# Transformer block with causal attention, shared feed-forward and routed experts

A Trainium2 kernel in raw Bass, and a series of changes to it. Each change is traced through the code, then its result is given.

For each of eight batches the kernel works through four head groups of 50 steps, each step a "num" or a "den" score tile that PE writes into a three-slot ring in `scores`. Queries and keys are split into three bf16 parts, sent through `scratch` in DRAM, and stacked as six product terms in `stack`. The exponentials of "num" tiles go to `probs`, which PE multiplies with `v_sb` into `y_ps`. Projections, transposes, feed-forward and experts share the PSUM tile `side` at the steps listed in `SIDE` and at `BRANCH`, with DVE reading each tile. Counting semaphores between SP, Pool, ACT, PE and DVE order everything, with thresholds computed from batch, group and step.

## The inputs

The reference program's inputs, by name, type and shape:

~~~text
L0_attn_x: float32 [8, 1024, 256]
L0_attn_Wqkv: float32 [256, 768]
L0_attn_Wout: float32 [256, 256]
L0_attn_bout: float32 [256]
L0_ffn_Ws1: float32 [256, 128]
L0_ffn_Ws2: float32 [128, 256]
L0_ffn_W1: float32 [8, 256, 128]
L0_ffn_W2: float32 [8, 128, 256]
L0_ffn_Wr: float32 [256, 8]
~~~

## The kernel

This version passes the check below. Parts that the changes do not touch are left out, as marked.

~~~python
import concourse.bass as bass
from concourse import mybir
from contextlib import ExitStack
import numpy as np
F32 = mybir.dt.float32
BF16 = mybir.dt.bfloat16
I32 = mybir.dt.int32
ALU = mybir.AluOpType
ACT = mybir.ActivationFunctionType
AXIS_X = mybir.AxisListType.X
B, C, D = 8, 1024, 256
H, DH = 16, 16
HG = 4
G = H // HG
P = 128
NB = C // P
KC = D // P
E, F = 8, 128
HALF = C // 2
PARTS, TERMS = 3, 6
ROWS = TERMS * DH
EPS = 1e-5
SCALE = 1.0 / DH ** 0.5
RING = 3
Q_TERMS = (0, 0, 0, 1, 1, 2)
K_TERMS = (0, 1, 2, 0, 1, 0)
FILLS = 2 * 2 * TERMS
CHUNKS = [
    [(0, 0, 0, 512, 512), (1, 0, 1, 512, 512)],
    [(0, 0, 2, 512, 512), (1, 0, 3, 512, 512)],
    [(0, 0, 4, 512, 512), (1, 0, 7, 896, 128), (1, 128, 5, 640, 384)],
    [(0, 0, 0, 0, 512), (1, 0, 6, 768, 256), (1, 256, 2, 256, 256)],
    [(0, 0, 1, 128, 384), (0, 384, 3, 384, 128)],
]
DIAGONALS = {2: [(0, 2, 512), (640, 1, 0)], 3: [(0, 2, 512), (768, 1, 0)], 4: [(0, 2, 384)]}
MASKS = {c: len(d) * HG for c, d in DIAGONALS.items()}
MASKS_UNIT = sum(MASKS.values())
def unit_steps():
    steps, dens = [], [("den", j, i) for j in range(HG) for i in range(NB)]
    for c, count in zip(range(5), (7, 7, 6, 6, 6)):
        steps += [("num", c, j) for j in (range(HG) if c < 4 else range(0, HG, 2))]
        steps += [dens.pop(0) for _ in range(count)]
    return steps
STEPS = unit_steps()
NSTEP = len(STEPS)
LAST_STEP = {c: max(s for s, x in enumerate(STEPS) if x[:2] == ("num", c)) for c in range(5)}
FIRST_DEN = next(s for s, x in enumerate(STEPS) if x[0] == "den")
PIECES = [(0, 0), (0, 1), (1, 0), (1, 1), (2, 0), (2, 1), (2, 2), (3, 1), (3, 0), (3, 2), (4, 0), (4, 1)]
PV_STEPS = [
    (6, 11, 21, 22, 30, 32, 34, 39, 42, 43, 47, 49),
    (8, 10, 16, 22, 32, 33, 36, 39, 42, 43, 47, 49),
    (8, 10, 16, 20, 30, 32, 34, 39, 42, 43, 47, 49),
    (7, 10, 17, 20, 30, 32, 37, 39, 42, 43, 47, 49),
]
PV_AT = [dict(zip(steps, PIECES)) for steps in PV_STEPS]
CHUNK_END = [(0, 1), (1, 1), (2, 2), (3, 2), (4, 1)]
Y_FIRST, Y_LAST = [(0, 0), (3, 0)], [(3, 1), (4, 1)]
TAKE_Y = [42, 41, 40, 41]
LOW_LAG = 3
RECIPROCALS = 27
SIDE = [
    {0: ("v", 0), 4: ("v", 1), 9: ("qk", 0), 13: ("v", 2), 16: ("qk", 1), 19: ("qk", 2), 26: ("qk", 3),
     28: ("v", 3)},
    {0: ("qk", 0), 7: ("qk", 1), 11: ("qk", 2), 18: ("qk", 3), 24: ("norm", 0), 26: ("norm", 1),
     28: ("acc", 0), 29: ("acc", 1), 35: ("acc", 2), 38: ("acc", 3)},
    {0: ("qk", 0), 5: ("t2", 0), 7: ("qk", 1), 8: ("t2", 1), 11: ("qk", 2), 15: ("t2", 2), 17: ("qk", 3),
     19: ("t2", 3), 24: ("route", 0), 25: ("route", 1), 28: ("norm", 0), 31: ("norm", 1), 35: ("acc", 0),
     37: ("acc", 1), 39: ("route", 2), 41: ("acc", 2), 44: ("acc", 3)},
    {0: ("xt", 0), 3: ("xt", 1), 5: ("xt", 2), 8: ("xt", 3), 11: ("qk", 0), 16: ("ffn", 0), 18: ("qk", 1),
     21: ("ffn", 1), 23: ("qk", 2), 28: ("ffn", 2), 31: ("qk", 3), 34: ("ffn", 3), 36: ("ffn", 4),
     38: ("ffn", 5), 41: ("ffn", 6), 45: ("ffn", 7)},
]
IN_TWO = {("v", 0), ("v", 1), ("v", 2), ("v", 3), ("qk", 0), ("qk", 2)}
FFN = [("up", 0), ("up", 1), ("down", 0), ("up", 2), ("down", 1), ("up", 3), ("down", 2), ("down", 3)]
PAIR_OF = {1: 1, 2: 0}
LAST_TILES = [("route", 0), ("ffn", 0), ("ffn", 1), ("route", 1), ("ffn", 2), ("ffn", 3), ("route", 2),
              ("ffn", 4), ("ffn", 5), ("ffn", 6), ("ffn", 7)]
TILES = {"v": 4, "xt": 4, "qk": 4 * G, "norm": 4, "acc": 8, "t2": 4, "route": 3, "ffn": 8, "gen": 12 * E}
STATS2 = (1, 44)
STATS1 = {(1, 47): 0, (2, 7): 1, (2, 11): 2, (2, 14): 3, (2, 48): 4}
COPY = (1, 44)
GAP = (2, 36)
BRANCH = (3, 10)
def runs(kind, g, first, last):
    if first and (kind in ("t2", "route", "ffn") or kind in ("norm", "acc") and PAIR_OF[g] == 1):
        return False
    return not (last and (kind == "xt" or kind == "qk" and g == G - 1))
def block(nc, x, w_qkv, w_out, b_out, ws1, ws2, w1, w2, wr, cos_in, sin_in, out):
    x_v = x.rearrange("b (n p) d -> b p n d", p=P)
    out_v = out.rearrange("b (n p) d -> b p n d", p=P)
    scratch = nc.dram_tensor("qk_parts", (2, PARTS, 2, DH * HG, C), BF16, kind="Internal").ap()
    with ExitStack() as ctx:
        def sb(name, shape, dt=F32):
            return ctx.enter_context(nc.sbuf_tensor(name, shape, dt))
        def ps(name, shape):
            return ctx.enter_context(nc.psum_tensor(name, shape, F32))
        def sem(name):
            return ctx.enter_context(nc.semaphore(name))
# ... lines 99 to 116 left out
        bias = sb("bias", [P, D])
        ident = sb("ident", [P, P])
        ones = sb("ones", [P, P])
        parts = sb("parts", [P, 2, PARTS, HALF], BF16)
        rest = sb("rest", [P, HALF])
        raw = sb("raw", [P, HALF])
        rot = sb("rot", [P, HALF])
        den = sb("den", [P, 2, NB, HG])
        rden = sb("rden", [P, NB, 2, HG])
        spread = [rest[:, :], rot[:, :]]
        stats = sb("stats", [P, NB, 6])
        mean_var = sb("mean_var", [P, 2, NB, 2])
        rstd = sb("rstd", [P, 2, NB])
        root = [sb(f"root{i}", [P, NB]) for i in range(3)]
        xn2t = sb("xn2t", [P, KC, C])
        hidden = sb("hidden", [P, 2 * P])
        hidden2 = sb("hidden2", [P, 2, 2 * P])
        logits_t = sb("logits_t", [P, 2 * P])
        logits = sb("logits", [P, NB, E])
# ... lines 136 to 147 left out
        side = ps("side", [P, HALF])[:, :]
        loaded = sem("loaded")
        tables_loaded = sem("tables_loaded")
        more_loaded = sem("more_loaded")
        consts = sem("consts")
        weights_ready = sem("weights_ready")
        x_loaded = sem("x_loaded")
        plain_sent = sem("plain_sent")
        rot_sent = sem("rot_sent")
        stacked = [sem("stacked0"), sem("stacked1")]
        out_sent = sem("out_sent")
        scores_ready = sem("scores_ready")
        exp_done = sem("exp_done")
        masked = sem("masked")
        chunk_used = sem("chunk_used")
        y_ready = sem("y_ready")
        y_taken = sem("y_taken")
        spread_ready = sem("spread_ready")
        den_used = sem("den_used")
# ... lines 167 to 184 left out
        MORE_LOADS = 13
        held = {e: sem(f"held_{e}") for e in ("sp", "pool", "pe", "dve")}
        def at1(b, per, k):
            return b * per + k + 1
        def score_tile(n):
            return scores[:, n % RING, :]
        def bank(n):
            n %= 2 * RING
            return scores[:, n // 2, n % 2 * HALF:(n % 2 + 1) * HALF]
        def at(b, per, k):
            return b * per + k
        stage = probs[:, 0, 0, 0:KC * 2 * D].rearrange("p (k n) -> p k n", k=KC)
        @program.sync
        def _(sp):
# ... lines 199 to 203 left out
            sp.dma_start(w_v[:, :, :], w_qkv_v[:, :, 2 * D:3 * D]).then_inc(more_loaded, 16)
            wo_v = w_out.rearrange("(p a j d) n -> a j d p n", p=2, a=2, j=HG)
            for a in range(2):
                for j in range(HG):
                    sp.dma_start(w_o[32 * j + DH * a:32 * j + DH * (a + 1), :, :], wo_v[a, j]).then_inc(more_loaded, 16)
            sp.dma_start(bias[:, :], b_out.rearrange("(a n) -> a n", a=1).to_broadcast([P, D])).then_inc(more_loaded, 16)
            sp.dma_start(ws1_sb[:, :, :], ws1.rearrange("(k p) f -> p k f", p=P)).then_inc(more_loaded, 16)
            sp.dma_start(ws2_sb[:, :], ws2).then_inc(more_loaded, 16)
            sp.dma_start(wr_sb[:, :, 0:E], wr.rearrange("(k p) e -> p k e", p=P)).then_inc(more_loaded, 16)
            def send_parts(b, g, outs=None):
                parity = g % 2
                if not (isinstance(b, int) and b == 0 and g == 0):
                    sp.wait_ge(stacked[1 - parity], at(b, 2 * FILLS * 16, (g + parity) // 2 * FILLS * 16))
                    sp.sem_inc(held["sp"], 1)
                for half in range(2):
                    for kind, sent in ((0, plain_sent), (1, rot_sent)):
                        sp.wait_ge(low_ready, at(b, 16, 4 * g + 2 * half + kind + 1))
                        sp.sem_inc(held["sp"], 1)
                        sp.dma_start(scratch[kind, :, :, :, half * HALF:(half + 1) * HALF].rearrange("c s r t -> (s r) c t"),
                                     parts[:, kind, :, :]).then_inc(sent, 16)
                        if half == 1:
                            if kind == 0 and not (isinstance(b, int) and b == 0 and g < 2):
                                sp.wait_ge(scores_ready, at(b, G * NSTEP, (g - 1) * NSTEP))
                                sp.sem_inc(held["sp"], 1)
                            fill_stacks(b, g, kind, sent)
                    if outs is not None:
                        send_out(outs, half)
            def fill_stacks(b, g, kind, sent):
                parity = g % 2
                sp.wait_ge(sent, at(b, 8 * 16, 2 * 16 * (g + 1)))
                sp.sem_inc(held["sp"], 1)
                src = scratch[kind].rearrange("c s (d h) t -> c s d (h t)", h=HG)
                for a, terms in enumerate((Q_TERMS, K_TERMS)):
                    for term, part in enumerate(terms):
                        sp.dma_start(stack[term:ROWS:TERMS, parity, kind, a, :], src[part, a]).then_inc(stacked[parity], 16)
            def batch(b, first, last):
                for g in range(G):
                    if g < G - 1:
                        send_parts(b, g + 1)
                    elif not last:
                        send_parts(b + 1, 0, None if first else b - 1)
                    if g == 1 and not last:
                        sp.wait_ge(x_copied, at(b, 1, 1))
                        sp.sem_inc(held["sp"], 1)
                        sp.dma_start(x_in[:, :, :], x_v[b + 1]).then_inc(x_loaded, 16)
                if not first:
                    for pair in range(0 if last else 2, G):
                        send_out(b - 1, pair)
            def send_out(b, g):
                sp.wait_ge(out_ready, at(b, G, g + 1))
                sp.sem_inc(held["sp"], 1)
                sp.dma_start(out_v[b][:, 2 * g:2 * g + 2, :], x_mid[:, 2 * g:2 * g + 2, :]).then_inc(out_sent, 16)
            sp.sem_inc(out_sent, 1)
            send_parts(0, 0)
            batch(0, True, False)
            with sp.Fori(1, B - 1) as b:
                batch(b, False, False)
            batch(B - 1, False, True)
            sp.wait_ge(taken["gen"], at1(B - 1, TILES["gen"], TILES["gen"]))
            for g in range(G):
                send_out(B - 1, g)
            sp.wait_ge(out_sent, at1(B, 16 * G, 0))
        @program.gpsimd
        def _(pool):
# ... lines 268 to 294 left out
            def low_part(b, g, t):
# ... lines 296 to 299 left out
                nc.gpsimd.tensor_tensor(parts[:, t % 2, 2, :], rest[:, :], parts[:, t % 2, 1, :], ALU.subtract
                                        ).then_inc(low_ready, 1)
            def load_experts(b):
                pool.wait_ge(routed_ready, at(b, 1, 1))
# ... lines 304 to 315 left out
            def batch(b, first, last):
                for g in range(G):
                    for s in range(NSTEP):
                        if (g, s) == COPY:
                            if not first:
                                pool.wait_ge(x_acc_used, at(b, 1, 0))
                            else:
                                pool.wait_ge(x_loaded, 16)
                            nc.gpsimd.tensor_tensor(x_acc[:, :, :], x_in[:, :, :],
                                                    bias[:, :].unsqueeze(1).to_broadcast([P, NB, D]), ALU.add
                                                    ).then_inc(x_copied, 1)
                        for c in DIAGONALS:
                            if s == LAST_STEP[c] + 1:
                                mask(b, g, c)
                        kind, t = SIDE[g].get(s - LOW_LAG, ("none", 0))
                        if kind == "qk" and runs("qk", g, first, last):
                            b1, g1 = (b, g + 1) if g < G - 1 else (b + 1, 0)
                            low_part(b1, g1, t)
                        if (g, s) == BRANCH and not first:
                            load_experts(b - 1)
# ... lines 336 to 354 left out
            def batch(b, first):
                for g in range(G):
                    for s, step in enumerate(STEPS):
                        act_step(b, first, g, s, step)
                        if (g, s) == GAP and not first:
                            exp_gap(b - 1)
# ... lines 361 to 382 left out
            def exp_gap(b):
                act.wait_ge(gap_ready, at(b, 1, 1))
                nc.scalar.activation(gap_exp[:, :], gap[:, :], ACT.Exp).then_inc(gap_exped, 1)
# ... lines 386 to 390 left out
        def _(pe):
            pe.wait_ge(consts, 8)
            def scores_step(b, first, g, s, step):
                n = g * NSTEP + s
                if n >= RING:
                    pe.wait_ge(exp_done, at(b, G * NSTEP, n - RING + 1))
                elif not first:
                    user = max(m for m in range(G * NSTEP) if m % RING == n)
                    pe.wait_ge(exp_done, at(b - 1, G * NSTEP, user + 1))
                tile = score_tile(n)
                q, k = (stack[0:ROWS, g % 2, 0 if step[0] == "den" else 1, a, :].rearrange("p (h t) -> p h t", h=HG)
                        for a in (0, 1))
                if step[0] == "den":
                    _, j, i = step
                    for half in range(2):
                        mm = nc.tensor.matmul(tile[:, half * HALF:(half + 1) * HALF], q[:, j, i * P:(i + 1) * P],
                                              k[:, j, half * HALF:(half + 1) * HALF], start=True, stop=True)
                else:
                    _, c, j = step
                    for h in ((j,) if c < 4 else (j, j + 1)):
                        for bank, col, i, q0, n in CHUNKS[c]:
                            col += (bank + h - j) * HALF
                            mm = nc.tensor.matmul(tile[:, col:col + n], k[:, h, i * P:(i + 1) * P], q[:, h, q0:q0 + n],
                                                  start=True, stop=True)
                mm.then_inc(scores_ready, 1)
            def heads_step(b, first, g, s):
                piece = PV_AT[g][s]
                c = piece[0]
                bank, col, i, q0, n = CHUNKS[c][piece[1]]
                col += bank * HALF
                if piece in Y_FIRST and not (first and g == 0 and c == 0):
                    pe.wait_ge(y_taken, at(b, 2 * G, 2 * g + Y_FIRST.index(piece)))
                if g == 0:
                    pe.wait_ge(taken["v"], at(b, 4, i // 2 + 1))
                if c in MASKS:
                    done = sum(m for k, m in MASKS.items() if k <= c)
                    pe.wait_ge(masked, at(b, G * MASKS_UNIT, g * MASKS_UNIT + done))
                else:
                    pe.wait_ge(exp_done, at(b, G * NSTEP, g * NSTEP + LAST_STEP[c] + 1))
                o0 = q0 % HALF
                for j in range(HG):
                    h = g * HG + j
                    mm = nc.tensor.matmul(y_ps[32 * j:32 * j + 32, o0:o0 + n], v_sb[:, i, h, :, :],
                                          probs[:, (5 * g + c) % 2, j, col:col + n], start=piece in Y_FIRST, stop=piece in Y_LAST,
                                          tile_position=(0, 32 * j), skip_group_check=True)
                if piece in CHUNK_END:
                    mm.then_inc(chunk_used, 1)
                elif piece in Y_LAST:
                    mm.then_inc(y_ready, 1)
# ... lines 440 to 445 left out
            def xt_tile(b, t, side=side):
                pe.wait_ge(xn_ready, at(b, 4, t + 1))
                for k in range(KC):
                    for i in range(2):
                        mm = nc.tensor.transpose(side[:, (2 * k + i) * P:(2 * k + i + 1) * P], xn[:, t % 2, i, k * P:(k + 1) * P],
                                                 ident[:, :])
                mm.then_inc(full["xt"], 1)
            def qk_tile(b, g, t, k, side=side):
                half = t // 2
                if t % 2 == 0:
                    if t == 0 and k == 0 and g == 0:
                        pe.wait_ge(taken["xt"], at(b, 4, 4))
                    mm = nc.tensor.matmul(side, w_qk[:, k, g, :], xnt[:, k, half * HALF:(half + 1) * HALF],
                                          start=k == 0, stop=k == KC - 1)
                    if k == 0:
                        return
                else:
                    pe.wait_ge(low_ready, at(b, 16, 4 * g + t))
                    for i in range(PARTS):
                        mm = nc.tensor.matmul(side, swap[:, :], parts[:, 0, i, :], start=i == 0, stop=i == PARTS - 1)
                mm.then_inc(full["qk"], 1)
            def norm_tile(b, pair, t, side=side):
                pe.wait_ge(spread_ready, at(b, 4, 2 * pair + t + 1))
                for i in range(NB // 2):
                    mm = nc.tensor.transpose(side[:, i * P:(i + 1) * P], spread[t][:, i * P:(i + 1) * P], ident[:, :])
                mm.then_inc(full["norm"], 1)
            def acc_tile(b, pair, t, side=side):
                if t == 0:
                    pe.wait_ge(taken["norm"], at(b, 4, 2 * pair + 2))
                for i in range(2):
                    mm = nc.tensor.matmul(side[:, i * D:(i + 1) * D], y_sb[:, pair, (2 * t + i) * P:(2 * t + i + 1) * P],
                                          w_o[:, pair, :], start=True, stop=True)
                mm.then_inc(full["acc"], 1)
            def t2_tile(b, t, side=side):
                pe.wait_ge(xn2_ready, at(b, 4, t + 1))
                for k in range(KC):
                    for i in range(2):
                        mm = nc.tensor.transpose(side[:, (2 * k + i) * P:(2 * k + i + 1) * P], xn[:, t % 2, i, k * P:(k + 1) * P],
                                                 ident[:, :])
                mm.then_inc(full["t2"], 1)
            def route_tile(b, t, side=side):
                if t == 0:
                    pe.wait_ge(taken["t2"], at(b, 4, 4))
                    for k in range(KC):
                        for j in range(4):
# ... lines 491 to 493 left out
                elif t == 1:
                    pe.wait_ge(taken["route"], at(b, TILES["route"], 1))
                    for i in range(2):
                        mm = nc.tensor.transpose(side[:, i * P:(i + 1) * P], logits_t[:, i * P:(i + 1) * P], ident[:, :])
                else:
                    pe.wait_ge(weight_ready, at(b, 1, 1))
                    mm = nc.tensor.matmul(side[:, 0:NB], ones[:, :], weight[:, :], start=True, stop=True)
                mm.then_inc(full["route"], 1)
            def ffn_tile(b, t, side=side):
                what, pair = FFN[t]
                if what == "up":
                    for k in range(KC):
                        mm = nc.tensor.matmul(side[:, 0:2 * P], ws1_sb[:, k, :], xn2t[:, k, 2 * pair * P:2 * (pair + 1) * P],
                                              start=k == 0, stop=k == KC - 1)
                else:
                    pe.wait_ge(hidden_ready, at(b, 4, pair + 1))
                    for i in range(2):
                        mm = nc.tensor.matmul(side[:, i * D:(i + 1) * D], hidden2[:, pair % 2, i * P:(i + 1) * P], ws2_sb[:, :],
                                              start=True, stop=True)
                mm.then_inc(full["ffn"], 1)
            def experts(b):
                pe.wait_ge(routed_ready, at(b, 1, 1))
                pe.sem_inc(held["pe"], 1)
                count = pe.value_load(routed_i[0:1, 0:1], min_val=0, max_val=C)
                with pe.If(count > 0):
                    with pe.Fori(0, E) as e:
                        base = at1(b, TILES["gen"], 0) + e * 12
                        pe.wait_ge(expert_loaded, at(b, 32 * E, 32) + e * 32)
                        pe.sem_inc(held["pe"], 1)
                        for pair in range(4):
                            pe.wait_ge(gate_ready, at(b, 4 * E, pair + 1) + e * 4)
                            pe.wait_ge(taken["gen"], base + 3 * pair)
                            for i in range(2):
                                mm = nc.tensor.transpose(side[:, i * P:(i + 1) * P], gate[:, i * P:(i + 1) * P], ident[:, :])
                            mm.then_inc(full["gen"], 1)
                            pe.wait_ge(taken["gen"], base + (3 * pair + 1))
                            for k in range(KC):
                                mm = nc.tensor.matmul(side[:, 0:2 * P], w1_now[:, k, :], xn2t[:, k, 2 * pair * P:2 * (pair + 1) * P],
                                                      start=k == 0, stop=k == KC - 1)
                            mm.then_inc(full["gen"], 1)
                            pe.wait_ge(taken["gen"], base + (3 * pair + 2))
                            for i in range(2):
                                mm = nc.tensor.matmul(side[:, i * D:(i + 1) * D], hidden[:, i * P:(i + 1) * P], w2_now[:, :],
                                                      start=True, stop=True)
                            mm.then_inc(full["gen"], 1)
                with pe.Else():
                    pe.sem_inc(full["gen"], TILES["gen"])
            def tile_of(b, g, kind, t):
# ... lines 542 to 546 left out
                return (b if kind == "v" else b + 1 if kind == "xt" else b - 1), t
            def side_step(b, first, last, g, s, before):
                second = (s - 1) in SIDE[g] and SIDE[g][s - 1] in IN_TWO
                if not second and s not in SIDE[g]:
                    return before
                kind, t = SIDE[g][s - 1 if second else s]
                if not runs(kind, g, first, last):
                    return before
                bb, n = tile_of(b, g, kind, t)
                if not second:
                    for k0, b0, n0 in before:
                        pe.wait_ge(taken[k0], (at1 if k0 in ("ffn", "gen") else at)(b0, TILES[k0], n0 + 1))
                if kind == "v":
                    v_tile(bb, t, int(second))
                elif kind == "xt":
                    xt_tile(bb, t)
                elif kind == "qk":
                    qk_tile(bb, n // 4, t, int(second))
                elif kind == "norm":
                    norm_tile(bb, n // 2, t)
                elif kind == "acc":
                    acc_tile(bb, n // 4, t)
                elif kind == "t2":
                    t2_tile(bb, t)
                elif kind == "route":
                    route_tile(bb, t)
                else:
                    ffn_tile(bb, t)
                return [(kind, bb, n)]
            def batch(b, first, last):
                before = [("qk", b, 3)] + ([] if first else [("ffn", b - 2, TILES["ffn"] - 1)])
                for g in range(G):
                    parity = g % 2
                    pe.wait_ge(stacked[parity], at(b, 2 * FILLS * 16, (g // 2 + 1) * FILLS * 16))
                    for s, step in enumerate(STEPS):
                        scores_step(b, first, g, s, step)
                        if s in PV_AT[g]:
                            heads_step(b, first, g, s)
                        before = side_step(b, first, last, g, s, before)
                        if (g, s) == BRANCH and not first:
                            for k0, b0, n0 in before:
                                pe.wait_ge(taken[k0], at(b0, TILES[k0], n0 + 1))
                            experts(b - 1)
                            before = before + [("gen", b - 1, TILES["gen"] - 1)]
            for t in range(4):
                xt_tile(0, t, bank(t))
            pe.wait_ge(weights_ready, 1)
            for t in range(4):
                for k in range(KC if t % 2 == 0 else 1):
                    qk_tile(0, 0, t, k, bank(4 + t))
            pe.wait_ge(more_loaded, 16 * MORE_LOADS)
            batch(0, True, False)
            with pe.Fori(1, B - 1) as b:
                batch(b, False, False)
            batch(B - 1, False, True)
            last = B - 1
            for t in range(2):
                norm_tile(last, 1, t, bank(t))
            for t in range(4):
                acc_tile(last, 1, t, bank(2 + t))
            for t in range(4):
                t2_tile(last, t, bank(t))
            pe.wait_ge(taken["t2"], at(last, 4, 4))
            for n, (kind, t) in enumerate(LAST_TILES):
                if n >= 4:
                    k0, t0 = LAST_TILES[n - 4]
                    pe.wait_ge(taken[k0], (at1 if k0 == "ffn" else at)(last, TILES[k0], t0 + 1))
                (route_tile if kind == "route" else ffn_tile)(last, t, bank(n % 4))
            pe.wait_ge(taken["ffn"], at1(last - 1, TILES["ffn"], TILES["ffn"]))
            experts(last)
        @program.vector
        def _(dve):
            def settle():
                dve.drain()
# ... lines 621 to 635 left out
            def block_stats(src, t):
                for i in (2 * t, 2 * t + 1):
                    nc.vector.bn_stats(stats[:, i, :], src[:, i, :])
            def layernorm_stats(which):
                settle()
                for i in range(NB):
                    nc.vector.bn_aggr(mean_var[:, which, i, :], stats[:, i, :])
                settle()
                inverse_root(NB, mean_var[:, which, :, 1], rstd[:, which, :])
# ... lines 645 to 661 left out
            def xt_tile(b, t, side=side):
                dve.wait_ge(full["xt"], at(b, 4, t + 1))
                nc.vector.tensor_copy(xnt[:, :, 2 * t * P:(2 * t + 2) * P], side.rearrange("p (k n) -> p k n", k=KC)
                                      ).then_inc(taken["xt"], 1)
                if t < 2:
                    layernorm(x_in, 0, t + 2, xn_ready)
# ... lines 668 to 671 left out
            def middle(kind):
                settle()
                nc.vector.tensor_copy(parts[:, kind, 1, :], rest[:, :]).then_inc(middle_ready, 1)
            def qk_tile(b, g, t, very_first, side=side):
                half = t // 2
                cols = slice(half * HALF, (half + 1) * HALF)
                dve.wait_ge(full["qk"], at(b, 16, 4 * g + t + 1))
                if not (very_first and half == 0):
                    dve.wait_ge((plain_sent, rot_sent)[t % 2], at(b, 8 * 16, 16 * (2 * g + half)))
                if t % 2 == 0:
                    if not (very_first and t == 0):
                        dve.wait_ge(low_ready, at(b, 16, 4 * g + t))
                    nc.vector.tensor_copy(raw[:, :], side).then_inc(taken["qk"], 1)
                    dve.drain().then_inc(raw_ready, 1)
                    split(0, raw[:, :])
                    middle(0)
                else:
                    dve.wait_ge(low_ready, at(b, 16, 4 * g + t))
                    nc.vector.tensor_tensor(rest[:, :], side, sin_sb[:, cols], ALU.mult).then_inc(taken["qk"], 1)
                    settle()
                    nc.vector.tensor_tensor(rot[:, :], rot[:, :], rest[:, :], ALU.add)
                    settle()
                    split(1, rot[:, :])
                    middle(1)
            def reciprocals(b, g):
                dve.wait_ge(exp_done, at(b, G * NSTEP, (g + 1) * NSTEP))
                nc.vector.reciprocal(rden[:, :, g % 2, :], den[:, g % 2, :, :]).then_inc(den_used, 1)
                settle()
            def spread_reciprocals(lows):
                dve.wait_ge(low_ready, lows)
                for t in range(2):
                    blocks = slice((1 - t) * NB // 2, (2 - t) * NB // 2)
                    for a in range(2):
                        last = nc.vector.tensor_copy(
                            spread[t].rearrange("p (i h a r) -> p i h a r", h=HG, a=2, r=DH)[:, :, :, a, :],
                            rden[:, blocks, a, :].unsqueeze(3).to_broadcast([P, NB // 2, HG, DH]))
                    last.then_inc(spread_ready, 1)
            def take_y(b, g, t):
                if t == 0:
# ... lines 711 to 719 left out
            def norm_tile(b, pair, t, side=side):
                dve.wait_ge(full["norm"], at(b, 4, 2 * pair + t + 1))
                y = y_sb[:, pair, (1 - t) * HALF:(2 - t) * HALF]
                nc.vector.tensor_tensor(y, side, y, ALU.mult).then_inc(taken["norm"], 1)
            def acc_tile(b, pair, t, side=side):
                if pair == 0 and t == 0:
# ... lines 726 to 728 left out
                blocks = slice(2 * t, 2 * t + 2)
                dve.wait_ge(full["acc"], at(b, 8, 4 * pair + t + 1))
                src = side.rearrange("p (i d) -> p i d", i=2)
                into = x_mid if pair else x_acc
                nc.vector.tensor_tensor(into[:, blocks, :], src, x_acc[:, blocks, :], ALU.add).then_inc(taken["acc"], 1)
                if pair:
                    if t == 3:
# ... lines 736 to 739 left out
            def t2_tile(b, t, side=side):
                dve.wait_ge(full["t2"], at(b, 4, t + 1))
                nc.vector.tensor_copy(xn2t[:, :, 2 * t * P:(2 * t + 2) * P], side.rearrange("p (k n) -> p k n", k=KC)
                                      ).then_inc(taken["t2"], 1)
                if t < 2:
                    layernorm(x_mid, 1, t + 2, xn2_ready)
            def route_tile(b, t, side=side):
                dve.wait_ge(full["route"], at(b, TILES["route"], t + 1))
                if t == 0:
                    nc.vector.tensor_copy(logits_t[:, :], side[:, 0:2 * P]).then_inc(taken["route"], 1)
                elif t == 1:
                    nc.vector.tensor_copy(logits[:, :, :].rearrange("p (j i) e -> p i j e", i=2),
                                          side[:, 0:2 * P].rearrange("p (i j e) -> p i j e", i=2, j=4)[:, :, :, 0:E]
                                          ).then_inc(taken["route"], 1)
                else:
                    nc.vector.tensor_reduce(routed[:, :], side[0:1, 0:NB], AXIS_X, ALU.add).then_inc(taken["route"], 1)
                    settle()
                    nc.vector.tensor_copy(routed_i[:, :], routed[:, :]).then_inc(routed_ready, 1)
# ... lines 758 to 763 left out
            def route(b):
# ... lines 765 to 768 left out
                settle()
                nc.vector.tensor_scalar(weight[:, :], weight[:, :], 1.0, None, ALU.is_ge).then_inc(weight_ready, 1)
            def ffn_tile(b, t, side=side):
                what, pair = FFN[t]
                dve.wait_ge(full["ffn"], at(b, TILES["ffn"], t + 1))
                if what == "up":
                    h = hidden2[:, pair % 2, :]
                    nc.vector.tensor_scalar(h, side[:, 0:2 * P], 0.0, None, ALU.max).then_inc(taken["ffn"], 1)
                    settle()
                    nc.vector.tensor_tensor(h, h, h, ALU.mult).then_inc(hidden_ready, 1)
                else:
                    y = x_mid[:, 2 * pair:2 * pair + 2, :]
                    nc.vector.tensor_tensor(y, side.rearrange("p (i d) -> p i d", i=2), y, ALU.add
                                            ).then_inc(taken["ffn"], 1)
                    dve.drain().then_inc(out_ready, 1)
            def experts(b):
                dve.wait_ge(routed_ready, at(b, 1, 1))
                dve.sem_inc(held["dve"], 1)
                count = dve.value_load(routed_i[0:1, 0:1], min_val=0, max_val=C)
                with dve.If(count > 0):
                    for i in range(NB):
                        nc.vector.tensor_scalar(prob[:, i, :], logits[:, i, :], top[:, i, 0:1], weight[:, i:i + 1],
                                                ALU.is_equal, ALU.mult)
                    settle()
                    with dve.Fori(0, E) as e:
                        base = at(b, TILES["gen"], 0) + e * 12
                        for pair in range(4):
                            for i in range(2):
                                last = nc.vector.tensor_copy(gate[:, i * P:(i + 1) * P],
                                                             prob[:, 2 * pair + i, bass.ds(e, 1)].to_broadcast([P, P]))
                            last.then_inc(gate_ready, 1)
                            settle()
                            dve.wait_ge(full["gen"], base + (3 * pair + 1))
                            nc.vector.tensor_copy(gate[:, :], side[:, 0:2 * P]).then_inc(taken["gen"], 1)
                            settle()
                            dve.wait_ge(full["gen"], base + (3 * pair + 2))
                            nc.vector.scalar_tensor_tensor(hidden2[:, 0, :], side[:, 0:2 * P], 0.0, gate[:, :], ALU.max, ALU.mult)
                            settle()
                            nc.vector.tensor_tensor(hidden[:, :], hidden2[:, 0, :], hidden2[:, 0, :], ALU.mult
                                                    ).then_inc(taken["gen"], 1)
                            dve.wait_ge(full["gen"], base + (3 * pair + 3))
                            x = x_mid[:, 2 * pair:2 * pair + 2, :]
                            nc.vector.tensor_tensor(x, side.rearrange("p (i d) -> p i d", i=2), x, ALU.add
                                                    ).then_inc(taken["gen"], 1)
                            settle()
                with dve.Else():
                    dve.sem_inc(taken["gen"], TILES["gen"])
                    dve.sem_inc(gate_ready, 4 * E)
                settle()
            def batch(b, first, last):
                for g in range(G):
                    b0, g0 = (b, g - 1) if g else (b - 1, G - 1)
                    for s in range(NSTEP):
                        kind, t = SIDE[g].get(s, ("none", 0))
                        if not runs(kind, g, first, last):
                            kind = "none"
                        if kind == "norm" and t == 0:
                            if g == 2:
                                reciprocals(b0, g0)
                            spread_reciprocals(at(b, 16, 12 if g == 1 else 16))
                        if s == RECIPROCALS and g != 2 and not (first and g == 0):
                            reciprocals(b0, g0)
                        if (g, s) == STATS2 and not first:
                            layernorm_stats(1)
                            for t0 in range(2):
                                layernorm(x_mid, 1, t0, xn2_ready)
                        if (g, s) in STATS1 and not last:
                            t0 = STATS1[g, s]
                            if t0 == 0:
                                dve.wait_ge(x_loaded, at(b, 16, 32))
                            if t0 < 4:
                                block_stats(x_in, t0)
                            else:
                                layernorm_stats(0)
                                for t0 in range(2):
                                    layernorm(x_in, 0, t0, xn_ready)
                        if s == TAKE_Y[g]:
                            take_y(b, g, 0)
                        if kind == "v":
                            v_tile(b, first, t)
                        elif kind == "xt":
                            xt_tile(b + 1, t)
                        elif kind == "qk":
                            b1, g1 = (b, g + 1) if g < G - 1 else (b + 1, 0)
                            qk_tile(b1, g1, t, False)
                        elif kind == "norm":
                            norm_tile(b - PAIR_OF[g], PAIR_OF[g], t)
                        elif kind == "acc":
                            acc_tile(b - PAIR_OF[g], PAIR_OF[g], t)
                        elif kind == "t2":
                            t2_tile(b - 1, t)
                        elif kind == "route":
                            if t == 2:
                                route(b - 1)
                            route_tile(b - 1, t)
                        elif kind == "ffn":
                            ffn_tile(b - 1, t)
                        if (g, s) == BRANCH and not first:
                            experts(b - 1)
                    take_y(b, g, 1)
# ... lines 869 to 878 left out
            dve.wait_ge(tables_loaded, 32)
            for t in range(4):
                qk_tile(0, 0, t, True, bank(4 + t))
            batch(0, True, False)
            with dve.Fori(1, B - 1) as b:
                batch(b, False, False)
            batch(B - 1, False, True)
            last_b = B - 1
            reciprocals(last_b, G - 1)
            spread_reciprocals(at(last_b, 16, 16))
            for t in range(2):
                norm_tile(last_b, 1, t, bank(t))
            for t in range(4):
                acc_tile(last_b, 1, t, bank(2 + t))
            layernorm_stats(1)
            for t in range(2):
                layernorm(x_mid, 1, t, xn2_ready)
            for t in range(4):
                t2_tile(last_b, t, bank(t))
# ... lines 898 to 902 left out
_INS = ['L0_attn_x', 'L0_attn_Wqkv', 'L0_attn_Wout', 'L0_attn_bout', 'L0_ffn_Ws1', 'L0_ffn_Ws2', 'L0_ffn_W1',
# ... lines 904 to 912 left out
def kernel(**inputs):
# ... lines 914 to 919 left out
    for name in _INS:
        a = _np.ascontiguousarray(inputs[name])
        arrays[f"in_{name}"] = a
        args.append(nc.dram_tensor(f"in_{name}", a.shape, _mybir.dt.from_np(a.dtype), kind="ExternalInput").ap())
    for name, a in zip(("cos", "sin"), rope_tables()):
        arrays[f"in_{name}"] = a
        args.append(nc.dram_tensor(f"in_{name}", a.shape, _mybir.dt.from_np(a.dtype), kind="ExternalInput").ap())
    args.append(nc.dram_tensor("out_0", (B, C, D), _mybir.dt.float32, kind="ExternalOutput").ap())
# ... lines 928 to 931 left out
~~~

## The check

Each version is built for the chip and then run in the instruction-level simulator with its race detector on. The run must end, and the outputs must be finite and agree with the reference within bounds. A version can fail by a data race (a PSUM bank conflict among them), a semaphore race, a deadlock, NaN or inf, wrong values, a read of memory that it has not written, or a refusal by the build. The simulator fills memory that was never written with NaN and refuses most reads of bytes that still belong to an earlier tile.

## Change 1, to the kernel above

~~~diff
--- before.py
+++ after.py
@@ -24,7 +24,7 @@
 RING = 3
 Q_TERMS = (0, 0, 0, 1, 1, 2)
 K_TERMS = (0, 1, 2, 0, 1, 0)
-FILLS = 2 * 2 * TERMS
+FILLS = 2 * TERMS
 CHUNKS = [
     [(0, 0, 0, 512, 512), (1, 0, 1, 512, 512)],
     [(0, 0, 2, 512, 512), (1, 0, 3, 512, 512)],
@@ -45,6 +45,7 @@
 NSTEP = len(STEPS)
 LAST_STEP = {c: max(s for s, x in enumerate(STEPS) if x[:2] == ("num", c)) for c in range(5)}
 FIRST_DEN = next(s for s, x in enumerate(STEPS) if x[0] == "den")
+FIRST_NUM = next(s for s, x in enumerate(STEPS) if x[0] == "num")
 PIECES = [(0, 0), (0, 1), (1, 0), (1, 1), (2, 0), (2, 1), (2, 2), (3, 1), (3, 0), (3, 2), (4, 0), (4, 1)]
 PV_STEPS = [
     (6, 11, 21, 22, 30, 32, 34, 39, 42, 43, 47, 49),
@@ -154,7 +155,8 @@
         x_loaded = sem("x_loaded")
         plain_sent = sem("plain_sent")
         rot_sent = sem("rot_sent")
-        stacked = [sem("stacked0"), sem("stacked1")]
+        plain_stacked = [sem("plain_stacked0"), sem("plain_stacked1")]
+        rot_stacked = [sem("rot_stacked0"), sem("rot_stacked1")]
         out_sent = sem("out_sent")
         scores_ready = sem("scores_ready")
         exp_done = sem("exp_done")
@@ -210,13 +212,13 @@
             sp.dma_start(ws1_sb[:, :, :], ws1.rearrange("(k p) f -> p k f", p=P)).then_inc(more_loaded, 16)
             sp.dma_start(ws2_sb[:, :], ws2).then_inc(more_loaded, 16)
             sp.dma_start(wr_sb[:, :, 0:E], wr.rearrange("(k p) e -> p k e", p=P)).then_inc(more_loaded, 16)
-            def send_parts(b, g, outs=None):
+            def send_parts(b, g):
                 parity = g % 2
-                if not (isinstance(b, int) and b == 0 and g == 0):
-                    sp.wait_ge(stacked[1 - parity], at(b, 2 * FILLS * 16, (g + parity) // 2 * FILLS * 16))
-                    sp.sem_inc(held["sp"], 1)
                 for half in range(2):
-                    for kind, sent in ((0, plain_sent), (1, rot_sent)):
+                    for kind, sent, stacked in ((0, plain_sent, plain_stacked), (1, rot_sent, rot_stacked)):
+                        if half == 0 and not (isinstance(b, int) and b == 0 and g == 0):
+                            sp.wait_ge(stacked[1 - parity], at(b, 2 * FILLS * 16, (g + parity) // 2 * FILLS * 16))
+                            sp.sem_inc(held["sp"], 1)
                         sp.wait_ge(low_ready, at(b, 16, 4 * g + 2 * half + kind + 1))
                         sp.sem_inc(held["sp"], 1)
                         sp.dma_start(scratch[kind, :, :, :, half * HALF:(half + 1) * HALF].rearrange("c s r t -> (s r) c t"),
@@ -225,10 +227,8 @@
                             if kind == 0 and not (isinstance(b, int) and b == 0 and g < 2):
                                 sp.wait_ge(scores_ready, at(b, G * NSTEP, (g - 1) * NSTEP))
                                 sp.sem_inc(held["sp"], 1)
-                            fill_stacks(b, g, kind, sent)
-                    if outs is not None:
-                        send_out(outs, half)
-            def fill_stacks(b, g, kind, sent):
+                            fill_stacks(b, g, kind, sent, stacked)
+            def fill_stacks(b, g, kind, sent, stacked):
                 parity = g % 2
                 sp.wait_ge(sent, at(b, 8 * 16, 2 * 16 * (g + 1)))
                 sp.sem_inc(held["sp"], 1)
@@ -241,13 +241,13 @@
                     if g < G - 1:
                         send_parts(b, g + 1)
                     elif not last:
-                        send_parts(b + 1, 0, None if first else b - 1)
+                        send_parts(b + 1, 0)
                     if g == 1 and not last:
                         sp.wait_ge(x_copied, at(b, 1, 1))
                         sp.sem_inc(held["sp"], 1)
                         sp.dma_start(x_in[:, :, :], x_v[b + 1]).then_inc(x_loaded, 16)
                 if not first:
-                    for pair in range(0 if last else 2, G):
+                    for pair in range(G):
                         send_out(b - 1, pair)
             def send_out(b, g):
                 sp.wait_ge(out_ready, at(b, G, g + 1))
@@ -511,11 +511,14 @@
                         mm = nc.tensor.matmul(side[:, i * D:(i + 1) * D], hidden2[:, pair % 2, i * P:(i + 1) * P], ws2_sb[:, :],
                                               start=True, stop=True)
                 mm.then_inc(full["ffn"], 1)
-            def experts(b):
+            def experts(b, before=()):
                 pe.wait_ge(routed_ready, at(b, 1, 1))
                 pe.sem_inc(held["pe"], 1)
                 count = pe.value_load(routed_i[0:1, 0:1], min_val=0, max_val=C)
                 with pe.If(count > 0):
+                    for k0, b0, n0 in before:
+                        pe.wait_ge(taken[k0], at(b0, TILES[k0], n0 + 1))
+                        pe.sem_inc(held["pe"], 1)
                     with pe.Fori(0, E) as e:
                         base = at1(b, TILES["gen"], 0) + e * 12
                         pe.wait_ge(expert_loaded, at(b, 32 * E, 32) + e * 32)
@@ -577,16 +580,17 @@
                 before = [("qk", b, 3)] + ([] if first else [("ffn", b - 2, TILES["ffn"] - 1)])
                 for g in range(G):
                     parity = g % 2
-                    pe.wait_ge(stacked[parity], at(b, 2 * FILLS * 16, (g // 2 + 1) * FILLS * 16))
                     for s, step in enumerate(STEPS):
+                        if s == FIRST_DEN:
+                            pe.wait_ge(plain_stacked[parity], at(b, 2 * FILLS * 16, (g // 2 + 1) * FILLS * 16))
+                        if s == FIRST_NUM:
+                            pe.wait_ge(rot_stacked[parity], at(b, 2 * FILLS * 16, (g // 2 + 1) * FILLS * 16))
                         scores_step(b, first, g, s, step)
                         if s in PV_AT[g]:
                             heads_step(b, first, g, s)
                         before = side_step(b, first, last, g, s, before)
                         if (g, s) == BRANCH and not first:
-                            for k0, b0, n0 in before:
-                                pe.wait_ge(taken[k0], at(b0, TILES[k0], n0 + 1))
-                            experts(b - 1)
+                            experts(b - 1, before)
                             before = before + [("gen", b - 1, TILES["gen"] - 1)]
             for t in range(4):
                 xt_tile(0, t, bank(t))
~~~

The change splits `stacked` into `plain_stacked` and `rot_stacked`, halves `FILLS`, moves every in-loop `send_out` behind the `send_parts` calls, and puts PE's `before` waits inside the `If` of `experts`. Two things are to be checked: whether each kind of `stack` and `scratch` is reused only after its own semaphore's full count, and whether no tile in `side` is overwritten unread on either path of `experts`.

For one kind and group, `fill_stacks` starts 2 x 6 = 12 DMAs of 16, so its semaphore gains 192 = `FILLS * 16`, and each parity gains 384 per batch. Before rewriting `scratch[kind]`, `send_parts` waits on that kind's other parity: in batch 0 for 192, 192 and 384 at `g` = 1, 2, 3, each the full total through group `g - 1`. `stack` is guarded by `scores_ready` at `(g - 1) * NSTEP`, which covers group `g - 2`, the last reader of that parity. PE waits for the rot total at step 0 and the plain total at step 4, ahead of each first reader. Both reuses are covered.

At `BRANCH`, step 10 of group 3, `before` names the last tile in `side`: `("xt", 3)`, or `("acc", 3)` in the last batch. With `count > 0`, the moved loop waits on its `taken` count before any transpose. The `Else` of PE writes no PSUM. `before` is extended, so the next side tile waits for the old tile and all 96 counts of `taken["gen"]` on either path.

Verdict: it passes the check.

Result: the version passed the check.

## Change 2, on top of change 1

~~~diff
--- before.py
+++ after.py
@@ -37,8 +37,8 @@
 MASKS_UNIT = sum(MASKS.values())
 def unit_steps():
     steps, dens = [], [("den", j, i) for j in range(HG) for i in range(NB)]
-    for c, count in zip(range(5), (7, 7, 6, 6, 6)):
-        steps += [("num", c, j) for j in (range(HG) if c < 4 else range(0, HG, 2))]
+    for chunks, count in zip(((), (0, 1), (2,), (3,), (4,)), (7, 7, 6, 6, 6)):
+        steps += [("num", c, j) for c in chunks for j in (range(HG) if c < 4 else range(0, HG, 2))]
         steps += [dens.pop(0) for _ in range(count)]
     return steps
 STEPS = unit_steps()
@@ -48,10 +48,10 @@
 FIRST_NUM = next(s for s, x in enumerate(STEPS) if x[0] == "num")
 PIECES = [(0, 0), (0, 1), (1, 0), (1, 1), (2, 0), (2, 1), (2, 2), (3, 1), (3, 0), (3, 2), (4, 0), (4, 1)]
 PV_STEPS = [
-    (6, 11, 21, 22, 30, 32, 34, 39, 42, 43, 47, 49),
-    (8, 10, 16, 22, 32, 33, 36, 39, 42, 43, 47, 49),
-    (8, 10, 16, 20, 30, 32, 34, 39, 42, 43, 47, 49),
-    (7, 10, 17, 20, 30, 32, 37, 39, 42, 43, 47, 49),
+    (13, 16, 19, 22, 30, 32, 34, 39, 42, 43, 47, 49),
+    (13, 15, 17, 22, 32, 33, 36, 39, 42, 43, 47, 49),
+    (13, 14, 17, 20, 30, 32, 34, 39, 42, 43, 47, 49),
+    (13, 14, 19, 21, 31, 32, 34, 40, 42, 43, 47, 49),
 ]
 PV_AT = [dict(zip(steps, PIECES)) for steps in PV_STEPS]
 CHUNK_END = [(0, 1), (1, 1), (2, 2), (3, 2), (4, 1)]
@@ -60,16 +60,15 @@
 LOW_LAG = 3
 RECIPROCALS = 27
 SIDE = [
-    {0: ("v", 0), 4: ("v", 1), 9: ("qk", 0), 13: ("v", 2), 16: ("qk", 1), 19: ("qk", 2), 26: ("qk", 3),
-     28: ("v", 3)},
-    {0: ("qk", 0), 7: ("qk", 1), 11: ("qk", 2), 18: ("qk", 3), 24: ("norm", 0), 26: ("norm", 1),
+    {0: ("qk", 0), 3: ("v", 0), 6: ("v", 1), 9: ("qk", 1), 11: ("qk", 2), 14: ("v", 2), 17: ("qk", 3), 20: ("v", 3)},
+    {0: ("qk", 0), 8: ("qk", 1), 11: ("qk", 2), 18: ("qk", 3), 24: ("norm", 0), 26: ("norm", 1),
      28: ("acc", 0), 29: ("acc", 1), 35: ("acc", 2), 38: ("acc", 3)},
-    {0: ("qk", 0), 5: ("t2", 0), 7: ("qk", 1), 8: ("t2", 1), 11: ("qk", 2), 15: ("t2", 2), 17: ("qk", 3),
-     19: ("t2", 3), 24: ("route", 0), 25: ("route", 1), 28: ("norm", 0), 31: ("norm", 1), 35: ("acc", 0),
+    {0: ("qk", 0), 4: ("t2", 0), 7: ("qk", 1), 9: ("t2", 1), 11: ("qk", 2), 15: ("t2", 2), 19: ("qk", 3),
+     21: ("t2", 3), 25: ("route", 0), 26: ("route", 1), 29: ("norm", 0), 31: ("norm", 1), 35: ("acc", 0),
      37: ("acc", 1), 39: ("route", 2), 41: ("acc", 2), 44: ("acc", 3)},
-    {0: ("xt", 0), 3: ("xt", 1), 5: ("xt", 2), 8: ("xt", 3), 11: ("qk", 0), 16: ("ffn", 0), 18: ("qk", 1),
-     21: ("ffn", 1), 23: ("qk", 2), 28: ("ffn", 2), 31: ("qk", 3), 34: ("ffn", 3), 36: ("ffn", 4),
-     38: ("ffn", 5), 41: ("ffn", 6), 45: ("ffn", 7)},
+    {0: ("xt", 0), 2: ("xt", 1), 5: ("xt", 2), 7: ("xt", 3), 9: ("qk", 0), 12: ("ffn", 0), 15: ("qk", 1),
+     17: ("qk", 2), 20: ("ffn", 1), 22: ("ffn", 2), 24: ("qk", 3), 27: ("ffn", 3), 30: ("ffn", 4),
+     33: ("ffn", 5), 36: ("ffn", 6), 39: ("ffn", 7)},
 ]
 IN_TWO = {("v", 0), ("v", 1), ("v", 2), ("v", 3), ("qk", 0), ("qk", 2)}
 FFN = [("up", 0), ("up", 1), ("down", 0), ("up", 2), ("down", 1), ("up", 3), ("down", 2), ("down", 3)]
@@ -599,6 +598,7 @@
                 for k in range(KC if t % 2 == 0 else 1):
                     qk_tile(0, 0, t, k, bank(4 + t))
             pe.wait_ge(more_loaded, 16 * MORE_LOADS)
+            pe.wait_ge(taken["qk"], 4)
             batch(0, True, False)
             with pe.Fori(1, B - 1) as b:
                 batch(b, False, False)
~~~

The change puts seven "den" steps first in each unit, joins the "num" steps of the first two chunks, reschedules `PV_STEPS` and `SIDE`, and adds a PE wait on `taken["qk"]` before the batches. Two things are to be checked: whether every startup tile in `scores` is read before `scores_step` overwrites it, and whether each `probs` buffer is refilled only after `chunk_used` without stalling PE.

The startup "xt" tiles lie in banks 0 to 3 of `scores`, and the "qk" tiles in `bank(4 + t)`: banks 4, 5, 0 and 1. PE's first startup "qk" tile waits for `taken["xt"]` at 4. On DVE, each `qk_tile` puts `.then_inc(taken["qk"], 1)` on the one instruction that reads `side`. The new `pe.wait_ge(taken["qk"], 4)` therefore stands for all four reads. It precedes step 0, a "den" step, which writes banks 0 and 1.

`probs` is indexed by `(5 * g + c) % 2`. Chunks 2, 3 and 4 have their scores at steps 22, 32 and 42; the chunks they replace end by steps 16, 22 and 36. The next group's chunks 0 and 1 start at steps 7 and 11, after pieces at 43 and 49. The Trainium skill's TensorE page says MATMULs complete in program order, so the old pieces are finished before the new scores exist. No piece comes before its chunk's last score, so PE cannot wait on a step that it has yet to issue: piece `(0, 0)` at step 13 needs `exp_done` 11, which `scores_step` at 13 already awaited with `n - RING + 1`.

Verdict: it passes the check.

Result: the version passed the check.

## Change 3, on top of change 2

~~~diff
--- before.py
+++ after.py
@@ -598,7 +598,6 @@
                 for k in range(KC if t % 2 == 0 else 1):
                     qk_tile(0, 0, t, k, bank(4 + t))
             pe.wait_ge(more_loaded, 16 * MORE_LOADS)
-            pe.wait_ge(taken["qk"], 4)
             batch(0, True, False)
             with pe.Fori(1, B - 1) as b:
                 batch(b, False, False)
~~~

The change removes PE's wait for four counts of `taken["qk"]` between the startup tiles and the first batch. Two things are to be checked: whether the vector engine's startup `qk_tile` calls have read their banks of `scores` before the first `scores_step` writes them, and whether PE's wait on `plain_stacked[0]` implies that all four of those reads are finished.

At startup, `qk_tile(0, 0, t, k, bank(4 + t))` fills banks 4, 5, 0 and 1 of `scores`, because `bank` takes `n %= 2 * RING`. DVE reads `t` = 2 from bank 0 into `raw`, and `t` = 3 from bank 1 with the multiply into `rest`. The first `scores_step` has `n` = 0, so its two halves write banks 0 and 1. Being below `RING` in the first batch, it waits for no `exp_done`. `before` holds `("qk", b, 3)`, but `side_step` runs after `scores_step`.

What remains is `plain_stacked[0]` at 192, since step 0 is a "den" step. SP issues those fills after `low_ready` 3, the count for `t` = 2, which proves only that banks 4, 5 and 0 were read. DVE's read for `t` = 3 itself waits for `low_ready` 3; of group 0's fills, only the rot ones need count 4. So nothing places that read of bank 1 before PE's second matmul of step 0 writes it. The Trainium skill's PSUM page calls this a bank collision: the hardware does not arbitrate, and the read can return wrong data.

Verdict: it fails with a data race.

Result: the version failed with a data race.

~~~text
PsumBankConflict: PSUM bank conflict (core 0): PE WRITE(scores) and the earlier DVE READ(scores) both use PSUM bank 1, partitions 0-31, and nothing orders them: the earlier instruction is DVE instruction #54 and engine PE is only synchronized with DVE instructions through #53. Two engines may not access one 2048-byte PSUM bank within the same 32-partition quadrant at the same time, reads included and whether or not their bytes overlap (here partitions 0-127 on DVE and 0-127 on PE): the bank is one single-ported RAM per partition and the hardware does not arbitrate. On trn2 the NEFF runs to completion and NRT reports TRAINIUM_NC_ERROR_TYPE_PSUM_COLLISION (NRT_EXEC_COMPLETED_WITH_ERR, code 1004), a colliding read can return corrupted data and a colliding Activation or DVE write is mostly dropped; measured for every pairing of a PE write, an Activation read or write and a DVE read or write in one block, clean across quadrants and across banks. Order the two with a semaphore wait, or put them on different banks. (neuron-cc's scheduler fences such pairs, in a pass concourse does not run; Tile serializes the accesses to each PSUM bank.)
[cut]
~~~

## Change 4, on top of change 1

~~~diff
--- before.py
+++ after.py
@@ -51,7 +51,7 @@
     (6, 11, 21, 22, 30, 32, 34, 39, 42, 43, 47, 49),
     (8, 10, 16, 22, 32, 33, 36, 39, 42, 43, 47, 49),
     (8, 10, 16, 20, 30, 32, 34, 39, 42, 43, 47, 49),
-    (7, 10, 17, 20, 30, 32, 37, 39, 42, 43, 47, 49),
+    (6, 11, 19, 21, 31, 32, 34, 40, 42, 43, 47, 49),
 ]
 PV_AT = [dict(zip(steps, PIECES)) for steps in PV_STEPS]
 CHUNK_END = [(0, 1), (1, 1), (2, 2), (3, 2), (4, 1)]
@@ -62,14 +62,14 @@
 SIDE = [
     {0: ("v", 0), 4: ("v", 1), 9: ("qk", 0), 13: ("v", 2), 16: ("qk", 1), 19: ("qk", 2), 26: ("qk", 3),
      28: ("v", 3)},
-    {0: ("qk", 0), 7: ("qk", 1), 11: ("qk", 2), 18: ("qk", 3), 24: ("norm", 0), 26: ("norm", 1),
+    {0: ("qk", 0), 8: ("qk", 1), 11: ("qk", 2), 18: ("qk", 3), 24: ("norm", 0), 26: ("norm", 1),
      28: ("acc", 0), 29: ("acc", 1), 35: ("acc", 2), 38: ("acc", 3)},
-    {0: ("qk", 0), 5: ("t2", 0), 7: ("qk", 1), 8: ("t2", 1), 11: ("qk", 2), 15: ("t2", 2), 17: ("qk", 3),
-     19: ("t2", 3), 24: ("route", 0), 25: ("route", 1), 28: ("norm", 0), 31: ("norm", 1), 35: ("acc", 0),
+    {0: ("qk", 0), 4: ("t2", 0), 7: ("qk", 1), 9: ("t2", 1), 11: ("qk", 2), 15: ("t2", 2), 19: ("qk", 3),
+     21: ("t2", 3), 25: ("route", 0), 26: ("route", 1), 29: ("norm", 0), 31: ("norm", 1), 35: ("acc", 0),
      37: ("acc", 1), 39: ("route", 2), 41: ("acc", 2), 44: ("acc", 3)},
-    {0: ("xt", 0), 3: ("xt", 1), 5: ("xt", 2), 8: ("xt", 3), 11: ("qk", 0), 16: ("ffn", 0), 18: ("qk", 1),
-     21: ("ffn", 1), 23: ("qk", 2), 28: ("ffn", 2), 31: ("qk", 3), 34: ("ffn", 3), 36: ("ffn", 4),
-     38: ("ffn", 5), 41: ("ffn", 6), 45: ("ffn", 7)},
+    {0: ("xt", 0), 2: ("xt", 1), 5: ("xt", 2), 7: ("xt", 3), 9: ("qk", 0), 12: ("ffn", 0), 15: ("qk", 1),
+     17: ("qk", 2), 20: ("ffn", 1), 22: ("ffn", 2), 24: ("qk", 3), 27: ("ffn", 3), 30: ("ffn", 4),
+     33: ("ffn", 5), 36: ("ffn", 6), 39: ("ffn", 7)},
 ]
 IN_TWO = {("v", 0), ("v", 1), ("v", 2), ("v", 3), ("qk", 0), ("qk", 2)}
 FFN = [("up", 0), ("up", 1), ("down", 0), ("up", 2), ("down", 1), ("up", 3), ("down", 2), ("down", 3)]
@@ -516,9 +516,6 @@
                 pe.sem_inc(held["pe"], 1)
                 count = pe.value_load(routed_i[0:1, 0:1], min_val=0, max_val=C)
                 with pe.If(count > 0):
-                    for k0, b0, n0 in before:
-                        pe.wait_ge(taken[k0], at(b0, TILES[k0], n0 + 1))
-                        pe.sem_inc(held["pe"], 1)
                     with pe.Fori(0, E) as e:
                         base = at1(b, TILES["gen"], 0) + e * 12
                         pe.wait_ge(expert_loaded, at(b, 32 * E, 32) + e * 32)
~~~

The change reschedules `SIDE` for the last three head groups and `PV_STEPS` for the last, and removes PE's `before` waits on `taken` inside the `If` of `experts`. Two things are to be checked: whether the "qk" tile in `side` at `BRANCH` is read before the transposes of `experts` overwrite it, and whether `take_y` and PE's head pieces still progress in the new order.

`("qk", 0)` now sits at step 9 of group 3 and is in `IN_TWO`, so PE finishes it at step 10 and then enters `experts`. DVE copies that tile to `raw` in its step 9 and enters its own `experts` at step 10. There `settle()` precedes the loop whose gate copies increment `gate_ready`. PE's first transpose waits for `gate_ready`. By the Trainium skill's PSUM page a drain waits for the engine to go fully idle, so that count implies the read is finished. In the last batch `runs` drops that "qk" tile, and the same holds for `("acc", 3)`, which DVE read in group 2. The `Else` writes nothing to `side`, and "ffn" at step 12 still waits for both entries of `before`.

In group 3, piece `(3, 1)` at step 40 gives `y_ready`, DVE calls `take_y` at 41, and `(3, 0)` at 42 waits for `y_taken`. The last side tile is at 39, so DVE reaches 41 needing nothing beyond PE's step 40. Groups 1 and 2 take at 41 and 40, after side tiles at 38 and 39. Group 3's chunks 0, 1 and 2 end at 11, 21 and 34, before their buffers' next scores at 22, 32 and 42. Both sides progress.

Verdict: it passes the check.

Result: the version passed the check.
